# A change to a kernel

A Trainium2 kernel in raw Bass. Each change is traced through the code before it is run; then its result is given, and at the end why.

## The inputs

From the reference program:

~~~python
kernel_name = 'mk_gnn_preln_d4_gnn_r8_a297b7'
~~~

The reference program's inputs, by name, type and shape:

~~~text
x: float32 [6250, 128]
src: int32 [106250]
dst: int32 [106250]
edge_attr_128: float32 [106250, 128]
edge_attr_64: float32 [106250, 64]
L0_gnn_We: float32 [64, 128]
L0_gnn_be: float32 [128]
L0_gnn_W1: float32 [128, 128]
L0_gnn_b1: float32 [128]
L0_gnn_W2: float32 [128, 128]
L0_gnn_b2: float32 [128]
L0_gnn_gamma: float32 [128]
L0_gnn_beta: float32 [128]
L0_gnn_eps: float32 []
L1_gnn_W: float32 [128, 256]
L1_gnn_b: float32 [128]
L2_gnn_W_l: float32 [128, 128]
L2_gnn_b_l: float32 [128]
L2_gnn_W_r: float32 [128, 128]
L2_gnn_b_r: float32 [128]
L2_gnn_W_e: float32 [128, 128]
L2_gnn_att: float32 [8, 16]
L2_gnn_b_att: float32 [128]
L2_gnn_W1: float32 [128, 512]
L2_gnn_b1: float32 [512]
L2_gnn_W2: float32 [512, 128]
L2_gnn_b2: float32 [128]
L2_gnn_g1: float32 [128]
L2_gnn_be1: float32 [128]
L2_gnn_g2: float32 [128]
L2_gnn_be2: float32 [128]
L3_gnn_W1: float32 [128, 128]
L3_gnn_att_src1: float32 [4, 32]
L3_gnn_att_dst1: float32 [4, 32]
L3_gnn_b1: float32 [128]
L3_gnn_W2: float32 [128, 128]
L3_gnn_att_src2: float32 [1, 128]
L3_gnn_att_dst2: float32 [1, 128]
L3_gnn_b2: float32 [128]
~~~

## The kernel

This version passes the check below. Parts that the changes do not touch are left out, as marked.

~~~python
from collections import namedtuple
from contextlib import ExitStack
import concourse.bass as bass
import concourse.mybir as mybir
import numpy as np
F32 = mybir.dt.float32
I32 = mybir.dt.int32
ALU = mybir.AluOpType
ACT = mybir.ActivationFunctionType
AX = mybir.AxisListType.X
DVE = mybir.EngineType.DVE
SP = mybir.EngineType.SP
P = 128
D = 128
N = 6250
E = 106250
TPG = 4
GE = TPG * P
# ... lines 19 to 50 left out
class At:
    def __init__(self, i, base, unroll=UNROLL):
        self.i, self.base, self.unroll = i, base, unroll
    def back(self, k):
        return At(self.i, self.base - k, self.unroll)
    def times(self, n, add=0):
        c = n * self.base + add
        return c if self.i is None else self.i * (n * self.unroll) + c
    def uses(self, slots, n=1):
        c = n * (self.base // slots + 1)
        return c if self.i is None else self.i * (n * (self.unroll // slots)) + c
    def nth(self, j=1, n=1):
        c = n * (self.base // 2) + j
        return c if self.i is None else self.i * n + c
    def slot(self, slots):
        return self.base % slots
    def exists(self):
        return self.i is not None or 0 <= self.base < G
    def batch(self):
        c = self.base // BATCH
        return c if self.i is None else self.i * (self.unroll // BATCH) + c
    def half(self):
        return self.base // BATCH % 2
    def closes(self, place):
        return self.exists() and self.base % BATCH == place
def within(nc, i, low, high):
    return nc.s_assert_within(i, low, high, skip_runtime_bounds_check_because="the loop's own bounds")
def sweep(nc, eng, first, steady, steady_end, last, emit):
    rounds = (steady_end + 1 - steady) // UNROLL
    for s in range(first, steady):
        emit(At(None, s))
    with eng.Fori(0, rounds) as i:
        i = within(nc, i, 0, rounds - 1)
        for j in range(UNROLL):
            emit(At(i, steady + j))
    for s in range(steady + rounds * UNROLL, last + 1):
        emit(At(None, s))
def sweep16(nc, eng, last, emit, first=AROUND):
    rounds = (G - first) // AROUND
    for t in range(first):
        emit(At(None, t, AROUND))
    with eng.Fori(0, rounds) as i:
        i = within(nc, i, 0, rounds - 1)
        for j in range(AROUND):
            emit(At(i, first + j, AROUND))
    for t in range(G, last + 1):
        emit(At(None, t, AROUND))
def chunk_of(t, off):
    n = t.base - off
    c = At(t.i, n // STEPS - BEHIND, AROUND // STEPS)
# ... lines 101 to 114 left out
def chunks(nc, eng, stages):
# ... lines 116 to 119 left out
    together(At(None, 0, 2))
    together(At(None, 1, 2), At(None, 2, 2))
    rounds = (CH - 3) // 2
    with eng.Fori(0, rounds) as i:
        i = within(nc, i, 0, rounds - 1)
        together(At(i, 3, 2), At(i, 4, 2))
def skewed(nc, eng, parts, stages):
    order = sorted(stages, key=lambda stage: (stage[1], -stage[0]))
# ... lines 128 to 133 left out
    for n in range(first):
        together(At(None, n, 2))
    with eng.Fori(0, rounds) as i:
        i = within(nc, i, 0, rounds - 1)
        together(At(i, first, 2))
        together(At(i, first + 1, 2))
    for n in range(first + 2 * rounds, CH + parts - 1):
        together(At(None, n, 2))
def wait_past(eng, sem, at, n, add):
    v = at.times(n, add)
    if at.i is not None or v > 0:
        eng.wait_ge(sem, v)
# ... lines 146 to 200 left out
        last = pe.transpose(out(b), source(b), ident[0:rows, 0:rows])
    return last
def piece(b):
    return slice(b * P, (b + 1) * P)
def node_phase(nc, name, ctx):
    def tile(part, shape, dt=F32):
        return ctx.enter_context(nc.sbuf_tensor(f"{name}_{part}", shape, dt))[:]
    return tile
def first_phase(nc, io, sb):
# ... lines 210 to 213 left out
    loads = [
# ... lines 215 to 219 left out
        (sb.L0_We, io.L0_We), (sb.L0_W1, io.L0_W1), (sb.L0_W2, io.L0_W2),
# ... lines 221 to 235 left out
        def tile(name, shape, dt=F32):
            return ctx.enter_context(nc.sbuf_tensor(f"setup_{name}", shape, dt))[:]
# ... lines 238 to 240 left out
        before = tile("before", [P, T], I32)
# ... lines 242 to 260 left out
        psum = sb.psum
        norm = LayerNorm(tile, "ln", s.ln, s.root)
        h = tile("h", [P, 2, TPG, D])
        bank = [psum[:, 6 + k, :] for k in range(2)]
# ... lines 265 to 406 left out
def edge_sweep(nc, io, sb, layer, narrow):
    W, WINDOWS = (NARROW, 1) if narrow else (P, TPG)
    AHEAD = 4 if narrow else 2
    H = {0: 0, 1: 1, 2: 8, 3: 4, 4: 1}[layer]
    soft = layer >= 2
    attr = {0: io.ea64T, 2: io.ea128T}.get(layer)
# ... lines 413 to 418 left out
    names = "onehot distance edge_term term_read relued scattered window_copied window_T order".split()
    if soft:
        names += ("onehotT_psum onehotT leaky logits logits_lane running lanes maxima_psum factor_log factor "
                  "factor_psum factor_copied shifted weights message").split()
    keeps = narrow and layer == 0
    s = sems(nc, phase, *names, "rel", gathered=8, attr=AHEAD, dst_rows=AHEAD, starts=AHEAD, onehot_out=8)
    rows_read = s.message if soft else s.term_read if layer == 0 else s.scattered
    with ExitStack() as ctx:
        def tile(name, shape, dt=F32):
            return ctx.enter_context(nc.sbuf_tensor(f"{phase}_{name}", shape, dt))[:]
        rel = sb.rel_group
        rows = tile("rows", [P, 8, TPG, width])
        onehot = tile("onehot", [P, 8, TPG, W])
        window = tile("window", [W, WINDOWS, D + H])
        if attr is not None:
            attrs = tile("attrs", [attr.shape[0], AHEAD, GE])
# ... lines 435 to 437 left out
        if layer == 2:
            distance = tile("distance", [P, TPG, W])
            one = tile("one", [P, 1])
            growth = tile("growth", [H, 2])
            relued = tile("relued", [P, 2, TPG, D])
        if soft:
            onehotT = tile("onehotT", [W, 2, GE])
            dst_rows = tile("dst_rows", [W, AHEAD, WINDOWS, dst_width])
            starts = tile("seg_starts", [H, AHEAD, GE + 1])
# ... lines 447 to 454 left out
        TERMS = 2 if narrow else 1
        term_bank = [sb.psum[:, k % TERMS, :] for k in range(2)]
# ... lines 457 to 465 left out
        with nc.Block() as block:
            @block.sync
            def _(sp):
                def store_onehot(g):
                    sp.wait_ge(s.onehot, g.times(1, 1))
                    sp.dma_start(io.onehots[bass.ds(g.times(1), 1)].rearrange("a p n -> (a p) n"),
                                 onehot[:, g.slot(8)].rearrange("p t w -> p (t w)")).then_inc(s.onehot_out[g.slot(8)], 16)
                def load(g):
# ... lines 474 to 476 left out
                    if layer != 1:
                        wait_past(sp, s.edge_term, g, 1, 1 - AHEAD)
                    if attr is not None:
                        sp.dma_start(attrs[:, g.slot(AHEAD), :], attr[:, bass.ds(g.times(GE), GE)]).then_inc(s.attr[g.slot(AHEAD)], 16)
                    if soft:
# ... lines 482 to 484 left out
                        for t in range(WINDOWS):
                            sp.dma_start(dst_rows[:, g.slot(AHEAD), t, :], dst_table[bass.ds(at[t], W), :]).then_inc(s.dst_rows[g.slot(AHEAD)], 16)
                        wait_past(sp, s.lanes, g, 1, 1 - AHEAD)
                        sp.dma_start(starts[:, g.slot(AHEAD), :],
                                     io.starts[0:1, bass.ds(g.times(GE), GE + 1)].rearrange("a n -> (a n)").partition_broadcast(H)).then_inc(s.starts[g.slot(AHEAD)], 16)
# ... lines 490 to 492 left out
                if keeps:
                    for g in range(G - 3, G):
                        store_onehot(At(None, g))
# ... lines 496 to 507 left out
            def _(act):
                def step(t):
                    g = t
                    if g.exists() and soft:
                        act.wait_ge(s.onehotT_psum, g.times(1, 1))
                        wait_past(act, s.edge_term, g, 1, -1)
                        act.activation(onehotT[:, g.slot(2)], onehotT_bank, ACT.Copy).then_inc(s.onehotT, 1)
                    g = t.back(3)
                    if g.exists() and soft:
                        act.wait_ge(s.shifted, g.times(1, 1))
                        wait_past(act, s.scattered, g, 1, -1)
                        act.activation(message[:, g.slot(2), :, D:D + H], shifted[:, g.slot(2)], ACT.Exp).then_inc(s.weights, 1)
                    g = t.back(4)
                    if g.exists():
                        act.wait_ge(s.scattered, g.times(1, 1))
# ... lines 523 to 525 left out
                    if g.exists() and layer == 0:
                        act.wait_ge(s.term_read, g.times(1, 1))
                        wait_past(act, s.scattered, g, 1, -1)
                        act.activation(message[:, g.slot(2)], term[:, g.slot(2)], ACT.Relu).then_inc(s.relued, 1)
# ... lines 530 to 535 left out
                    g = At(t.i, t.base + 1)
                    if g.exists() and layer == 2:
                        if g.base == 0:
                            act.wait_ge(s.order, FIRST)
                        wait_past(act, s.onehot, g, 1, 0)
                        wait_past(act, s.scattered, g, 1, -7)
# ... lines 542 to 547 left out
                        act.activation(onehot[:, g.slot(8)], distance, ACT.Relu, scale=-1.0, bias=one).then_inc(s.onehot, 1)
# ... lines 549 to 560 left out
                    if g.exists() and layer == 2:
                        act.wait_ge(s.edge_term, g.times(1, 1))
                        wait_past(act, s.term_read, g, 1, -1)
                        act.activation(relued[:, g.slot(2)].rearrange("p t n -> p (t n)"), term_bank[g.slot(2)], ACT.Relu, scale=0.8).then_inc(s.relued, 1)
# ... lines 565 to 568 left out
            def _(pe):
                def step(t):
# ... lines 571 to 578 left out
                    if g.exists() and soft:
                        pe.wait_ge(s.onehot, g.times(1, 1))
                        wait_past(pe, s.onehotT, g, 1, 0)
                        settle(pe)
                        for k in range(TPG):
                            last = pe.transpose(onehotT_bank[:, piece(k)], onehot[:, g.slot(8), k], sb.ident)
                        last.then_inc(s.onehotT_psum, 1)
                    g = t.back(4)
                    if g.exists():
                        wait_past(pe, s.window_copied, g, 1, 0)
                        pe.wait_ge(s.onehot, g.times(1, 1))
                        if soft:
                            pe.wait_ge(s.message, g.times(1, 1))
                        elif layer == 0:
                            pe.wait_ge(s.relued, g.times(1, 1))
                        else:
                            pe.wait_ge(s.gathered[g.slot(8)], g.uses(8, 16 * TPG))
                        for k in range(TPG):
                            what = rows[:, g.slot(8), k, :] if layer == 1 else message[:, g.slot(2), k, :]
                            last = pe.matmul(window_bank[:, 0 if narrow else k, :], onehot[:, g.slot(8), k], what,
                                             start=not narrow or k == 0, stop=not narrow or k == TPG - 1)
                        last.then_inc(s.scattered, 1)
                    g = t
                    if g.exists() and layer != 1:
                        wait_past(pe, s.term_read, g, 1, 1 - TERMS)
                        if attr is not None:
                            pe.wait_ge(s.attr[g.slot(AHEAD)], g.uses(AHEAD, 16))
                        if layer == 2:
                            pe.wait_ge(s.gathered[g.slot(8)], g.uses(8, 16 * TPG))
                        if soft:
                            pe.wait_ge(s.dst_rows[g.slot(AHEAD)], g.uses(AHEAD, 16 * WINDOWS))
                            pe.wait_ge(s.onehotT, g.times(1, 1))
                        for k in range(TPG):
                            out = term_bank[g.slot(2)][:, k * TERM:(k + 1) * TERM]
                            if attr is not None:
                                last = pe.matmul(out, attrs[:, g.slot(AHEAD), piece(k)], sb.L0_We if layer == 0 else sb.L2_We,
# ... lines 615 to 617 left out
                            if soft:
                                last = pe.matmul(out, onehotT[:, g.slot(2), piece(k)],
                                                 dst_rows[:, g.slot(AHEAD), 0 if narrow else k, dst_width - TERM:dst_width],
                                                 start=attr is None, stop=True)
                        last.then_inc(s.edge_term, 1)
# ... lines 623 to 647 left out
            def _(v):
# ... lines 649 to 669 left out
                def step(t):
# ... lines 671 to 691 left out
                    def onehots(g):
                        wait_past(v, s.scattered, g, 1, -7)
                        if keeps and g.base >= 8:
                            v.wait_ge(s.onehot_out[g.slot(8)], g.back(8).uses(8, 16))
                        v.tensor_tensor(onehot[:, g.slot(8)], sb.iota[:, 0:W].unsqueeze(1).broadcast_to([P, TPG, W]),
                                        rel[:, bass.ds(g.times(TPG), TPG)].unsqueeze(2).broadcast_to([P, TPG, W]), ALU.is_equal).then_inc(s.onehot, 1)
                    g = t.back(3)
                    if g.exists() and soft:
                        v.wait_ge(s.factor_psum, g.times(1, 1))
                        wait_past(v, s.weights, g, 1, -1)
                        v.tensor_tensor(shifted[:, g.slot(2)], logits[:, g.slot(2)], maxima_bank.rearrange("p (t h) -> p t h", t=TPG),
                                        ALU.subtract).then_inc(s.shifted, 1)
                    if At(t.i, t.base + 1).exists() and layer != 2:
                        onehots(At(t.i, t.base + 1))
# ... lines 706 to 709 left out
                    if g.exists() and layer == 0:
                        v.wait_ge(s.edge_term, g.times(1, 1))
                        v.wait_ge(s.gathered[g.slot(8)], g.uses(8, 16 * TPG))
                        wait_past(v, s.relued, g, 1, -1)
                        v.tensor_tensor(term[:, g.slot(2)], term_bank[g.slot(2)].rearrange("p (t n) -> p t n", t=TPG), rows[:, g.slot(8)], ALU.add).then_inc(s.term_read, 1)
                    if g.exists() and soft and layer != 2:
                        v.wait_ge(s.edge_term, g.times(1, 1))
                        v.wait_ge(s.gathered[g.slot(8)], g.uses(8, 16 * TPG))
                        wait_past(v, s.logits, g, 1, 0)
                        v.tensor_tensor(linear, term_bank[g.slot(2)][:, 0:TPG * H].rearrange("p (t h) -> p t h", t=TPG),
                                        rows[:, g.slot(8), :, D:D + H], ALU.add).then_inc(s.term_read, 1)
                    g = t.back(2)
                    if g.exists() and soft:
                        v.wait_ge(s.logits_lane, g.times(1, 1))
                        v.wait_ge(s.starts[g.slot(AHEAD)], g.uses(AHEAD, 16))
                        wait_past(v, s.factor_log, g, 1, 0)
                        before = running[:, 1 - g.slot(2), GE - 1:GE]
                        v.tensor_tensor_scan(running[:, g.slot(2)], starts[:, g.slot(AHEAD), 0:GE], lane_bank[0:H], before,
                                             ALU.add, ALU.max).then_inc(s.running, 1)
                    g = t.back(1)
                    if g.exists() and layer == 2:
                        v.wait_ge(s.relued, g.times(1, 1))
                        wait_past(v, s.logits, g, 1, -1)
                        v.scalar_tensor_tensor(term[:, g.slot(2)], term_bank[g.slot(2)].rearrange("p (t n) -> p t n", t=TPG), 0.2, relued[:, g.slot(2)],
                                               ALU.mult, ALU.add).then_inc(s.term_read, 1)
                    if g.exists() and soft and layer != 2:
                        v.wait_ge(s.term_read, g.times(1, 1))
# ... lines 737 to 739 left out
                    if g.exists() and soft:
                        v.wait_ge(s.running, g.times(1, 1))
                        wait_past(v, s.maxima_psum, g, 1, -1)
                        v.tensor_tensor_scan(maxima[:, g.slot(2), ::-1], starts[:, g.slot(AHEAD), GE:0:-1], running[:, g.slot(2), ::-1],
                                             NEG, ALU.add, ALU.max).then_inc(s.lanes, 1)
                    g = t.back(3)
                    if g.exists() and soft:
                        v.wait_ge(s.weights, g.times(1, 1))
                        wait_past(v, s.scattered, g, 1, -1)
# ... lines 749 to 752 left out
                    if g.exists() and soft and layer != 2:
                        v.wait_ge(s.lanes, g.times(1, 1))
                        wait_past(v, s.factor, g, 1, -1)
                        v.tensor_scalar(factor_log[:, g.slot(2):g.slot(2) + 1], running[:, 1 - g.slot(2), GE - 1:GE], maxima[:, g.slot(2), 0:1], 0.0,
                                        ALU.subtract, ALU.min).then_inc(s.factor_log, 1)
                    g = t.back(1)
                    if g.exists() and layer == 2:
                        v.wait_ge(s.term_read, g.times(1, 1))
                        v.tensor_tensor(term[:, g.slot(2)], term[:, g.slot(2)], sb.L2_att.unsqueeze(1).broadcast_to([P, TPG, D]), ALU.mult).then_inc(s.leaky, 1)
                    if g.exists() and layer == 2:
                        v.wait_ge(s.leaky, g.times(1, 1))
                        wait_past(v, s.shifted, g, 1, -1)
                        v.tensor_reduce(logits[:, g.slot(2)], term[:, g.slot(2)].rearrange("p t (h c) -> p t h c", h=H), AX, ALU.add).then_inc(s.logits, 1)
                if not narrow:
                    v.wait_ge(s.rel, 16)
                sweep(nc, v, -1, 7, G - 2, G + 4, step)
    phase_end(nc, s)
class MlpNodes:
    def __init__(self, nc, io, sb, tile, banks):
        self.io, self.sb = io, sb
        self.up_bank, self.down_bank = banks
        self.s = sems(nc, "nodes0", "scale", "mean_var", "var", "root", "rstd", "bn_scale", "bn_shift", in_=2, up=2, mid=2, down=2, out=2, stats=2)
        self.one_eps = tile("one_eps", [P, 1])
        self.h_in = tile("h_in", [P, 2, CN])
        self.mid = tile("mid", [P, 2, CN])
        self.stat = tile("stat", [P, NCH, 6])
        self.mean_var = tile("mean_var", [P, 2])
        self.std = tile("std", [P, 1])
    def combine(self, v, c):
        k, s = c.slot(2), self.s
        freed(v, s.up, c)
        v.scalar_tensor_tensor(self.h_in[:, k], self.sb.hT[:, chunk_nodes(c)], self.one_eps, self.sb.sums[:, chunk_nodes(c)],
                               ALU.mult, ALU.add).then_inc(s.in_[k], 1)
    def up(self, pe, c, t):
        k, s = c.slot(2), self.s
        pe.wait_ge(s.in_[k], c.nth())
        passed(pe, s.mid, c)
        settle(pe)
        pe.matmul(self.up_bank[:, 0:CN], self.sb.L0_W1, self.h_in[:, k], start=True, stop=True).then_inc(s.up[k], 1)
    def relu(self, act, c, t):
        k, s = c.slot(2), self.s
        act.wait_ge(s.up[k], c.nth())
        freed(act, s.down, c)
        act.activation(self.mid[:, k], self.up_bank[:, 0:CN], ACT.Relu, bias=self.sb.L0_b1).then_inc(s.mid[k], 1)
    def down(self, pe, c, t):
        k, s = c.slot(2), self.s
        pe.wait_ge(s.mid[k], c.nth())
        passed(pe, s.out, c)
        settle(pe)
        pe.matmul(self.down_bank[:, 0:CN], self.sb.L0_W2, self.mid[:, k], start=True, stop=True).then_inc(s.down[k], 1)
    def out(self, act, c, t):
        k, s = c.slot(2), self.s
        act.wait_ge(s.down[k], c.nth())
        act.wait_ge(s.in_[k], c.nth())
        settle(act)
        act.activation(self.sb.sums[:, chunk_nodes(c)], self.down_bank[:, 0:CN], ACT.Identity, bias=self.sb.L0_b2).then_inc(s.out[k], 1)
    def statistics(self, v, c, t):
        k, s = c.slot(2), self.s
        v.wait_ge(s.out[k], c.nth())
        passed(v, s.out, c)
        settle(v)
        v.bn_stats(self.stat[:, bass.ds(c.times(1), 1), :].rearrange("p c s -> p (c s)"), self.sb.sums[:, bass.ds(c.times(SN), SN)]).then_inc(s.stats[k], 1)
    def batch_norm(self, v):
        s, sb = self.s, self.sb
        v.wait_ge(s.stats[0], NCH - NCH // 2)
        v.wait_ge(s.stats[1], NCH // 2)
        v.bn_aggr(self.mean_var, self.stat.rearrange("p c s -> p (c s)")).then_inc(s.mean_var, 1)
        v.wait_ge(s.mean_var, 1)
        v.tensor_scalar(self.std, self.mean_var[:, 1:2], LN_EPS, None, ALU.add).then_inc(s.var, 1)
        v.wait_ge(s.root, 1)
        v.reciprocal(self.std, self.std).then_inc(s.rstd, 1)
        v.wait_ge(s.rstd, 1)
        v.tensor_tensor(sb.bn_scale, self.std, sb.L0_gamma, ALU.mult).then_inc(s.bn_scale, 1)
        v.wait_ge(s.bn_scale, 1)
        v.tensor_tensor(sb.bn_shift, sb.bn_scale, self.mean_var[:, 0:1], ALU.mult).then_inc(s.bn_shift, 1)
        v.wait_ge(s.bn_shift, 1)
        v.tensor_tensor(sb.bn_shift, sb.L0_beta, sb.bn_shift, ALU.subtract).then_inc(s.bn_shift, 1)
    def take_root(self, act):
        act.wait_ge(self.s.var, 1)
        act.activation(self.std, self.std, ACT.Sqrt).then_inc(self.s.root, 1)
# ... lines 833 to 839 stand in the diff
        def tile(name, shape, dt=F32):
# ... lines 841 to 847 stand in the diff
        nodes = MlpNodes(nc, io, sb, tile, [sb.psum[:, k, :] for k in (2, 3)])
        with nc.Block() as block:
            @block.sync
            def _(sp):
# ... lines 852 to 858 stand in the diff
                                 onehot[:, g.slot(8)].rearrange("p t w -> p (t w)")).then_inc(s.onehot_out[g.slot(8)], 16)
                def step(t):
                    if t.back(3).exists():
# ... lines 862 to 867 stand in the diff
            @block.gpsimd
            def _(pool):
                for g in range(G):
                    k = g % AROUND
                    if g >= AROUND:
                        pool.wait_ge(s.term_read, g + 1 - AROUND)
                    for t in range(TPG):
                        pool.indirect_dma_start(rows[:, k, t, :], None, io.table0[0:NCH * CN],
                                                bass.IndirectOffsetOnAxis(sb.sources[:, g * TPG + t:g * TPG + t + 1], 0)).then_inc(s.gathered[k], 16)
            @block.scalar
            def _(act):
                def step(t):
                    g = t.back(1)
                    if g.exists():
                        act.wait_ge(s.term_read, g.times(1, 1))
                        act.activation(term[:, g.slot(4)], term[:, g.slot(4)], ACT.Relu).then_inc(s.relued, 1)
                    node_steps(act, t, (2, nodes.relu), (4, nodes.out))
                sweep16(nc, act, LAST, step, 4 * AROUND)
                nodes.take_root(act)
            @block.tensor
# ... lines 888 to 896 stand in the diff
                    pe.wait_ge(s.onehot, g.times(1, 1))
                    pe.wait_ge(s.relued, g.times(1, 1))
                    wait_past(pe, s.order, g, 1, -1)
                    settle(pe)
# ... lines 901 to 906 stand in the diff
                    if t.back(3).exists():
                        scatter(t.back(3))
                    node_steps(pe, t, (1, nodes.up), (3, nodes.down))
                sweep16(nc, pe, LAST, step, 4 * AROUND)
            @block.vector
            def _(v):
                v.tensor_scalar(nodes.one_eps, sb.L0_eps, 1.0, None, ALU.add).then_inc(nodes.s.scale, 1)
                v.memset(sb.sums, 0.0).then_inc(s.cleared, 1)
                v.wait_ge(s.cleared, 1)
                v.wait_ge(nodes.s.scale, 1)
                loaded = {}
                def column(t, g):
                    if t.i is None:
                        _, at = nc.values_load_multi_w_load_instructions(sb.window_row[0:1, bass.ds(g.times(TPG), 1)], engines=[DVE], min_val=0, max_val=N,
                                                                         skip_runtime_bounds_check_because=BOUND)
                        return at[0]
                    if t.base % BATCH == 0:
                        row = sb.window_row[0:1, bass.ds(g.times(TPG), BATCH * TPG)].rearrange("a (g t) -> a g t", t=TPG)[:, :, 0]
                        _, at = nc.values_load_multi_w_load_instructions(row, engines=[DVE], min_val=0, max_val=N,
                                                                         skip_runtime_bounds_check_because=BOUND)
                        for k in range(BATCH):
                            loaded[t.base + k] = at[k]
                    return loaded[t.base]
                def onehots(g):
                    if g.back(8).exists():
                        v.wait_ge(s.scattered, g.back(8).times(1, 1))
                        v.wait_ge(s.onehot_out[g.slot(8)], g.back(8).uses(8, 16))
                    v.tensor_tensor(onehot[:, g.slot(8)], sb.iota[:, 0:W].unsqueeze(1).broadcast_to([P, TPG, W]),
                                    sb.rel_group[:, bass.ds(g.times(TPG), TPG)].unsqueeze(2).broadcast_to([P, TPG, W]), ALU.is_equal).then_inc(s.onehot, 1)
                def add_rows(g):
                    v.wait_ge(s.edge_term, g.times(1, 1))
                    v.wait_ge(s.gathered[g.slot(AROUND)], g.uses(AROUND, 16 * TPG))
                    wait_past(v, s.scattered, g, 1, -3)
                    v.tensor_tensor(term[:, g.slot(4)], term_bank[g.slot(4)].rearrange("p (t n) -> p t n", t=TPG), rows[:, g.slot(AROUND)], ALU.add).then_inc(s.term_read, 1)
                def add(t, g):
                    columns = sb.sums[:, bass.ds(column(t, g), W)]
                    v.wait_ge(s.scattered, g.times(1, 1))
                    wait_past(v, s.order, g, 1, 0)
                    v.tensor_tensor(columns, columns, window[g.slot(2)], ALU.add).then_inc(s.order, 1)
                def combine(v, c, t):
                    g = t.back(STEPS + 1)
                    if t.i is None and g.base >= G:
                        g = At(None, G - 1, AROUND)
                    v.wait_ge(s.order, g.times(1, 1))
                    nodes.combine(v, c)
                def step(t):
                    if t.exists():
                        onehots(t)
                        add_rows(t)
                    if t.back(4).exists():
                        add(t, t.back(4))
                    node_steps(v, t, (0, combine), (5, nodes.statistics))
                sweep16(nc, v, LAST, step, 4 * AROUND)
                nodes.batch_norm(v)
    phase_end(nc, tuple(s) + tuple(nodes.s))
class MeanNodes:
    def __init__(self, nc, io, sb, tile, banks):
        self.io, self.sb = io, sb
        self.own_bank, self.sum_bank, self.flip_bank, self.proj_bank = banks
        self.s = sems(nc, "nodes1", staged=2, products=2, degree=2, alone=2, inverse=2, mean=2, own=2, summed=2, x_new=2,
                      stats=2, mean_var=2, var=2, root=2, rstd=2, shift=2, h=2, flipped=2, kept=2, copied=2, proj=2, rows=2, stored=2)
        self.h_in = tile("h_in", [P, 2, CN])
        self.sum_in = tile("sum_in", [P, 2, CN])
        self.degree_in = sb.rel_group[0:1, 0:2 * CN].rearrange("p (k n) -> p k n", k=2)
        self.degree = tile("degree", [P, 2, CB])
        self.alone = tile("alone", [P, 2, CB])
        self.inverse = tile("inverse", [P, 2, CB])
        self.mean = tile("mean", [P, 2, CB, D])
        self.stat = tile("stat", [P, 2, CB, 6])
        self.mean_var = tile("mean_var", [P, 2, CB, 2])
        self.std = tile("std", [P, 2, CB])
        self.rstd = tile("rstd", [P, 2, CB])
        self.shift = tile("shift", [P, 2, CB])
        self.h = tile("h", [P, 2, CB, D])
        self.h_out = tile("h_out", [P, 2, CN])
        self.rows = tile("node_rows", [P, 2, CB, 2 * D])
        self.bias_own = self.own_bank[:, 0:CN].rearrange("p (b f) -> p b f", b=CB)
        self.own_sum = self.own_bank[:, CN:2 * CN].rearrange("p (b f) -> p b f", b=CB)
        self.sums = self.sum_bank[:, 0:CN].rearrange("p (b f) -> p b f", b=CB)
        self.degrees = self.sum_bank[:, CN:CN + CB]
        self.proj = self.proj_bank.rearrange("p (b f) -> p b f", b=CB)
    def stage(self, act, c):
# ... lines 989 to 995 left out
        k, s, sb = c.slot(2), self.s, self.sb
# ... lines 997 to 1102 left out
        k, s, io = c.slot(2), self.s, self.io
# ... lines 1104 to 1109 left out
def sum_sweep(nc, io, sb):
    W, DSTS, ONEHOTS = NARROW, 4, 8
    phase = "sum1"
    names = "cleared matched flat scattered order replicated origin targets".split()
    s = sems(nc, phase, *names, gathered=AROUND, onehot=ONEHOTS, onehotT_out=2, dst=DSTS)
    LAST = STEPS * (NCH - 1 + BEHIND) + 14
    with ExitStack() as ctx:
        def tile(name, shape, dt=F32):
            return ctx.enter_context(nc.sbuf_tensor(f"{phase}_{name}", shape, dt))[:]
        rows = tile("rows", [P, AROUND, TPG, D + 1])
        onehot = tile("onehot", [P, ONEHOTS, TPG, W])
# ... lines 1121 to 1123 left out
        same = tile("same", [W, 2, GE])
# ... lines 1125 to 1131 left out
        with nc.Block() as block:
            @block.sync
            def _(sp):
                def load_onehot(g):
                    k = g.slot(ONEHOTS)
                    wait_past(sp, s.scattered, g, 1, 1 - ONEHOTS)
                    sp.dma_start(onehot[:, k].rearrange("p t w -> p (t w)"),
                                 io.onehots[bass.ds(g.times(1), 1)].rearrange("a p n -> (a p) n")).then_inc(s.onehot[k], 16)
# ... lines 1140 to 1168 left out
            def _(pool):
                for g in range(G):
                    k = g % AROUND
                    if g >= AROUND:
                        pool.wait_ge(s.scattered, g + 1 - AROUND)
# ... lines 1174 to 1177 left out
            def _(act):
                def stage(act, c, t):
                    g = t.back(LAG + 2)
                    if t.i is None and g.base >= G:
                        g = At(None, G - 1, AROUND)
                    act.wait_ge(s.order, g.times(ORDER, ORDER))
                    nodes.stage(act, c)
                def step(t):
                    if t.exists():
# ... lines 1187 to 1189 left out
                        if t.back(AROUND).exists():
                            act.wait_ge(s.scattered, t.back(AROUND).times(1, 1))
# ... lines 1192 to 1196 left out
            def _(pe):
                def scatter(g):
                    k, q = g.slot(AROUND), g.slot(2)
                    pe.wait_ge(s.onehot[g.slot(ONEHOTS)], g.uses(ONEHOTS, 16))
# ... lines 1201 to 1204 left out
                    for b in range(TPG):
                        pe.matmul(window[q], rows[:, g.slot(AROUND), b, 0:D], onehot[:, g.slot(ONEHOTS), b], start=b == 0, stop=b == TPG - 1)
                    pe.matmul(degrees[q], counts[:, k:k + 1], sb.ident[0:W, 0:W], start=True, stop=True).then_inc(s.scattered, 1)
# ... lines 1208 to 1213 left out
            def _(v):
                v.memset(sb.sums, 0.0).then_inc(s.cleared, 1)
                v.memset(sb.weight_sums[0:1], 0.0).then_inc(s.cleared, 1)
                v.wait_ge(s.cleared, 2)
# ... lines 1218 to 1237 left out
                def add(t, g):
                    at, q = column(t, g), g.slot(2)
                    v.wait_ge(s.scattered, g.times(1, 1))
# ... lines 1241 to 1255 left out
        self.io, self.sb, self.last = io, sb, layer == 4
# ... lines 1257 to 1344 left out
        k, s, io = c.slot(2), self.s, self.io
# ... lines 1346 to 1370 left out
def soft_sweep(nc, io, sb, layer):
    H = {2: 8, 3: 4, 4: 1}[layer]
    L, W = H * BATCH, NARROW
# ... lines 1374 to 1378 left out
    AHEAD = 4
    DST = AHEAD if full else BATCH
# ... lines 1381 to 1383 left out
    names = ("order cleared starts_in cont_in rows_T rows_out edge_term z leaky src_out logits lanes_out running backward fend carry_psum carry shift init_psum init maxima "
             "shifted factor_log weights_lane factor spread weights_T weights_out factor_psum factor_out columns message "
             "scattered window_copied window_T").split()
    s = sems(nc, phase, *names, gathered=AROUND, attr=AHEAD, dst_rows=DST, onehotT=4, onehot=4)
    with ExitStack() as ctx:
        def tile(name, shape, dt=F32):
            return ctx.enter_context(nc.sbuf_tensor(f"{phase}_{name}", shape, dt))[:]
        rows = tile("rows", [P, AROUND, TPG, width])
        onehot = tile("onehot", [P, 4, TPG, W])
# ... lines 1393 to 1397 left out
        weights = tile("weights", [P, 2, TPG, L])
# ... lines 1399 to 1407 left out
        if full:
            attrs = tile("attrs", [P, AHEAD, GE])
            dst_rows = tile("dst_rows", [2 * W, AHEAD, D])
# ... lines 1411 to 1416 left out
        term_bank = sb.psum[:, 0, :]
# ... lines 1418 to 1430 left out
        def added(act, t):
            g = t.back(LAG + 2)
            if t.i is None and g.base >= G:
                g = At(None, G - 1, AROUND)
            act.wait_ge(s.order, g.times(ORDER, ORDER))
        def side(g):
            return slice(g.slot(2) * W, g.slot(2) * W + W)
        def pair(g):
            return g.slot(8) // 2
        with nc.Block() as block:
            @block.sync
            def _(sp):
                def load_first(g):
                    k = g.slot(AHEAD)
                    wait_past(sp, s.edge_term, g, 1, 1 - AHEAD)
                    if full:
                        sp.dma_start(attrs[:, k], io.ea128T[:, bass.ds(g.times(GE), GE)]).then_inc(s.attr[k], 16)
# ... lines 1448 to 1452 left out
                    if full:
                        sp.dma_start(dst_rows[side(g), k], dst_table[bass.ds(at[0], W), :]).then_inc(s.dst_rows[k], 16)
                    else:
                        if g.base == 0 and g.i is None:
                            sp.wait_ge(s.cleared, CLEARED)
                        j = g.slot(BATCH)
                        sp.dma_start(dst_cols[side(g), j // 2, j::BATCH], dst_table[bass.ds(at[0], W), dst_width - H:dst_width],
                                     allow_slow_non_contiguous=True).then_inc(s.dst_rows[j], 16)
                def load_starts(g):
                    if g.back(BATCH).exists():
                        sp.wait_ge(s.backward, g.back(BATCH).uses(BATCH))
                    else:
                        sp.wait_ge(s.cleared, CLEARED)
# ... lines 1466 to 1470 left out
                def load_onehot(g):
                    k = g.slot(4)
                    wait_past(sp, s.scattered, g, 1, -3)
                    sp.dma_start(onehot[:, k].rearrange("p t w -> p (t w)"),
                                 io.onehots[bass.ds(g.times(1), 1)].rearrange("a p n -> (a p) n")).then_inc(s.onehot[k], 16)
# ... lines 1476 to 1499 left out
            def _(act):
                def take_sources(g):
                    for j in range(BATCH):
                        x = At(g.i, g.base + j, AROUND)
# ... lines 1504 to 1510 left out
                def step(t):
# ... lines 1512 to 1514 left out
                    if g.closes(0):
                        q = g.half()
                        act.wait_ge(s.weights_T, g.uses(BATCH))
                        if not full and g.back(2 * BATCH).exists():
                            act.wait_ge(s.scattered, g.back(BATCH).times(1))
                        act.activation(weights[:, q].rearrange("p t l -> p (t l)"), weights_bank, ACT.Copy).then_inc(s.weights_out, 1)
                    g = t.back(LAG)
                    if g.exists() and full:
                        act.wait_ge(s.weights_out, g.uses(BATCH))
                        wait_past(act, s.scattered, g, 1, -1)
                        j = g.slot(BATCH)
                        act.activation(message[:, g.slot(2), :, D:D + H], weights[:, g.half(), :, j::BATCH], ACT.Copy).then_inc(s.columns, 1)
# ... lines 1527 to 1532 left out
                    if g.exists() and full:
                        act.wait_ge(s.scattered, g.times(1, 1))
# ... lines 1535 to 1558 left out
            def _(pe):
                def edge_terms(g):
                    k = g.slot(AHEAD)
                    pe.wait_ge(s.gathered[g.slot(AROUND)], g.uses(AROUND, 16 * TPG))
                    wait_past(pe, s.rows_out, g, 1, 0)
                    settle(pe)
                    for b in range(TPG):
                        last = pe.transpose(rows_bank[:, piece(b)], rows[:, g.slot(AROUND), b, :], sb.ident)
                    last.then_inc(s.rows_T, 1)
                    wait_past(pe, s.z, g, 1, 0)
                    pe.wait_ge(s.attr[k], g.uses(AHEAD, 16))
                    pe.wait_ge(s.dst_rows[k], g.uses(AHEAD, 16))
                    pe.wait_ge(s.onehotT[pair(g)], g.uses(8, 16))
                    pe.matmul(term_bank, sb.L2_We, attrs[:, k], start=True, stop=False)
                    pe.matmul(term_bank, dst_rows[side(g), k], onehotT[side(g), pair(g)], start=False, stop=True).then_inc(s.edge_term, 1)
# ... lines 1574 to 1579 left out
                def dst_logits(g):
# ... lines 1581 to 1588 left out
                    pe.matmul(lane_bank[g.half()], dst_cols[:, j // 2], onehotT[:, pair(g)], start=j == 1, stop=False).then_inc(s.edge_term, 2)
# ... lines 1590 to 1595 left out
                def scatter(g):
                    k = g.slot(4)
                    wait_past(pe, s.window_copied, g, 1, 0)
                    pe.wait_ge(s.onehot[k], g.uses(4, 16))
                    pe.wait_ge(s.columns, g.times(1, 1))
                    pe.wait_ge(s.message, g.times(1, 1))
                    for b in range(TPG):
                        last = pe.matmul(window_bank, onehot[:, k, b], message[:, g.slot(2), b, :], start=b == 0, stop=b == TPG - 1)
                    last.then_inc(s.scattered, 1)
                def scatter_T(g):
# ... lines 1606 to 1608 left out
                    pe.wait_ge(s.onehot[k], g.uses(4, 16))
                    pe.wait_ge(s.weights_out, g.uses(BATCH))
                    settle(pe)
                    for b in range(TPG):
                        pe.matmul(bank[0:H, P:P + W], weights[:, q, b, j::BATCH], onehot[:, k, b], start=b == 0, stop=b == TPG - 1)
                    pe.wait_ge(s.message, g.times(1, 1))
                    settle(pe)
                    for b in range(TPG):
                        last = pe.matmul(bank[:, 0:W], message[:, g.slot(4), b, :], onehot[:, k, b], start=b == 0, stop=b == TPG - 1)
                    last.then_inc(s.scattered, 1)
# ... lines 1619 to 1624 left out
                def step(t):
                    if t.exists():
                        (edge_terms if full else dst_logits)(t)
# ... lines 1628 to 1666 left out
            def _(v):
                v.memset(sb.sums, 0.0).then_inc(s.cleared, 1)
                v.memset(sb.weight_sums[0:H], 0.0).then_inc(s.cleared, 1)
                v.memset(starts[:, GE:GE + 1], 0.0).then_inc(s.cleared, 1)
                v.memset(carry[:, 0:1], 0.0).then_inc(s.cleared, 1)
                if not full:
                    v.memset(dst_cols, 0.0).then_inc(s.cleared, 1)
                v.wait_ge(s.cleared, CLEARED)
# ... lines 1675 to 1687 left out
                def add(t, g):
# ... lines 1689 to 1696 left out
                    v.wait_ge(s.window_T if full else s.scattered, g.times(1, 1))
# ... lines 1698 to 1742 left out
                def weigh(g):
                    j = g.slot(BATCH)
                    v.wait_ge(s.weights_out, g.uses(BATCH))
                    wait_past(v, s.scattered, g, 1, -1 if full else -3)
# ... lines 1747 to 1750 left out
                def step(t):
# ... lines 1752 to 1770 left out
                    if g.exists() and full:
                        v.wait_ge(s.edge_term, g.times(1, 1))
                        v.wait_ge(s.rows_out, g.times(1, 1))
                        v.tensor_tensor(z[:, g.slot(2)], term_bank, z[:, g.slot(2)], ALU.add).then_inc(s.z, 1)
# ... lines 1775 to 1848 left out
def norm1_phase(nc, io, sb, name="norm1"):
# ... lines 1850 to 2042 left out
def ffn_phase(nc, io, sb, name="ffn"):
# ... lines 2044 to 2344 left out
def build(nc, io):
    def dram(name, shape):
        return nc.dram_tensor(name, shape, F32, kind="Internal").ap()
    io = named(
        **io,
        starts=dram("segment_starts", (1, EP + 1)), cont=dram("segment_goes_on", (1, EP)),
        rel_tile=dram("rel_tile", (P, T)), lane_starts=dram("lane_starts", (G // BATCH, 8 * BATCH, GE)), lane_cont=dram("lane_cont", (G // BATCH, 8 * BATCH, GE)),
        onehots=dram("onehots", (G, P, TPG * NARROW)), onehotsT=dram("onehotsT", (G, NARROW, GE)),
        table0=dram("table0", (NP, D)), table1=dram("table1", (NP, D + 1)),
# ... lines 2354 to 2357 left out
    with ExitStack() as ctx:
        def tile(name, shape, dt=F32):
            return ctx.enter_context(nc.sbuf_tensor(name, shape, dt))[:]
        sb = named(
# ... lines 2362 to 2370 left out
            L0_We=tile("L0_We", [64, D]), L0_W1=tile("L0_W1", [P, D]), L0_W2=tile("L0_W2", [P, D]),
# ... lines 2372 to 2382 left out
            psum=ctx.enter_context(nc.psum_tensor("psum", [P, 8, GE], F32))[:],
# ... lines 2384 to 2390 left out
def laid_out(a):
# ... lines 2392 to 2399 left out
    row = lambda x: np.asarray(x).reshape(-1)
# ... lines 2401 to 2403 left out
    return {
# ... lines 2405 to 2416 left out
        "ea64T": pad_rows(np.asarray(a["edge_attr_64"]), EP).T,
# ... lines 2418 to 2422 left out
        "L0_We": a["L0_gnn_We"], "L0_W1": a["L0_gnn_W1"], "L0_W2": a["L0_gnn_W2"],
# ... lines 2424 to 2439 left out
    arrays, io = {}, {}
# ... lines 2441 to 2443 left out
        io[name] = nc.dram_tensor(f"in_{name}", value.shape, mybir.dt.from_np(value.dtype), kind="ExternalInput").ap()
# ... lines 2445 to 2448 left out
~~~

## The check

Each version is built for the chip and then run in the instruction-level simulator with its race detector on. The run must end, and the outputs must be finite and agree with the reference within bounds. A version can fail by a data race, a semaphore race, a deadlock, NaN or inf, wrong values, a read of memory that it has not written, or a refusal by the build. The simulator fills memory that was never written with NaN and refuses most reads of bytes that still belong to an earlier tile.

## Change 1, to the kernel above

~~~diff
--- before.py
+++ after.py
@@ -833,7 +833,7 @@
 def term_sweep(nc, io, sb):
     W, AHEAD = NARROW, 8
     phase = "term0"
-    names = "cleared onehot edge_term term_read relued scattered order".split()
+    names = "cleared onehot edge_term term_read relued scattered order weights".split()
     s = sems(nc, phase, *names, gathered=AROUND, attr=AHEAD, onehot_out=8)
     LAST = STEPS * (NCH - 1 + BEHIND) + 8
     with ExitStack() as ctx:
@@ -841,7 +841,9 @@
             return ctx.enter_context(nc.sbuf_tensor(f"{phase}_{name}", shape, dt))[:]
         rows = tile("rows", [P, AROUND, TPG, D])
         onehot = tile("onehot", [P, 8, TPG, W])
-        attrs = tile("attrs", [64, AHEAD, GE])
+        attrs = tile("attrs", [P, AHEAD, GE // 2])
+        We = tile("We", [P, D])
+        halves = (slice(0, 64), slice(64, P))
         term = tile("term", [P, 4, TPG, D])
         term_bank = [sb.psum[:, k, :] for k in (0, 1, 6, 7)]
         window = [sb.psum[:, 4 + k, 0:W] for k in range(2)]
@@ -852,7 +854,8 @@
                 def load_attrs(g):
                     k = g.slot(AHEAD)
                     wait_past(sp, s.edge_term, g, 1, 1 - AHEAD)
-                    sp.dma_start(attrs[:, k, :], io.ea64T[:, bass.ds(g.times(GE), GE)]).then_inc(s.attr[k], 16)
+                    for h in range(2):
+                        sp.dma_start(attrs[halves[h], k, :], io.ea64T[:, bass.ds(g.times(GE, h * (GE // 2)), GE // 2)]).then_inc(s.attr[k], 16)
                 def store_onehot(g):
                     sp.wait_ge(s.onehot, g.times(1, 1))
                     sp.dma_start(io.onehots[bass.ds(g.times(1), 1)].rearrange("a p n -> (a p) n"),
@@ -862,6 +865,8 @@
                         store_onehot(t.back(3))
                     if t.exists():
                         load_attrs(t)
+                for h in range(2):
+                    sp.dma_start(We[halves[h]], io.L0_We).then_inc(s.weights, 16)
                 sweep16(nc, sp, G + 3, step, AROUND)
                 for k in range(8):
                     sp.wait_ge(s.onehot_out[k], 16 * (G // 8))
@@ -888,9 +893,10 @@
             def _(pe):
                 def edge_terms(g):
                     wait_past(pe, s.term_read, g, 1, -3)
-                    pe.wait_ge(s.attr[g.slot(AHEAD)], g.uses(AHEAD, 16))
-                    for b in range(TPG):
-                        last = pe.matmul(term_bank[g.slot(4)][:, piece(b)], attrs[:, g.slot(AHEAD), piece(b)], sb.L0_We, start=True, stop=True)
+                    pe.wait_ge(s.attr[g.slot(AHEAD)], g.uses(AHEAD, 32))
+                    for b in range(TPG // 2):
+                        for h in range(2):
+                            last = pe.matmul(term_bank[g.slot(4)][:, piece(2 * h + b)], attrs[halves[h], g.slot(AHEAD), piece(b)], We[halves[h]], start=True, stop=True)
                     last.then_inc(s.edge_term, 1)
                 def scatter(g):
                     q = g.slot(2)
@@ -901,6 +907,7 @@
                     for b in range(TPG):
                         last = pe.matmul(window[q], term[:, g.slot(4), b, :], onehot[:, g.slot(8), b], start=b == 0, stop=b == TPG - 1)
                     last.then_inc(s.scattered, 1)
+                pe.wait_ge(s.weights, 32)
                 def step(t):
                     if t.exists():
                         edge_terms(t)
~~~

### Trace

1. The diff, hunk by hunk.
   - Names: a semaphore `weights` is added to `term0`.
   - Tiles: `attrs` goes from `[64, 8, 512]` to `[128, 8, 256]`. `We` `[P, D]` is new, and `halves` names partitions 0-63 and 64-127.
   - `load_attrs`: two DMAs replace one, both on `s.attr[k]`.
   - Sync prologue: two DMAs of `io.L0_We` into the halves of `We`, on `s.weights`.
   - `edge_terms`: the wait becomes `g.uses(AHEAD, 32)`. Four matmuls run in the order b, then h, into `term_bank[g.slot(4)]` (banks 0, 1, 6, 7), with operands in `halves[h]`.
   - PE prologue: `pe.wait_ge(s.weights, 32)`.

2. Space. `attrs` took 8 * 512 * 4 = 16384 bytes on each partition and now takes 8 * 256 * 4 = 8192. `We` adds 128 * 4 = 512. The sum falls by 7680 bytes, so the phase needs less SBUF than before.

3. Who writes `We` before its first read? The two loads each fill 64 partitions from `io.L0_We`. Its SBUF form is `tile("L0_We", [64, D])`, and it is loaded by the pair `(sb.L0_We, io.L0_We)`, so the shapes are 64 x 128 on both sides. Each load adds 16 and PE waits for 32 before its sweep. The Trainium skill's DMA page says that only the full count means the data has landed. Here 32 is the total of both loads, and neither can supply more than 16. All 128 partitions are therefore written before the first matmul. The sync engine issues these loads before its sweep and waits for nothing first, so no cycle arises.

4. Does each column go to the right place? `g.times(GE, h * (GE // 2))` is 512g + 256h. For g=0 the halves start at 0 and 256. In the loop `times` returns `self.i * (n * self.unroll) + c`, with the added 256h inside `c`, so a middle group has the same offset. Within a half, `piece(b)` for b=0,1 is columns 0-127 and 128-255, so the edges start at 256h + 128b. The output piece is 2h+b, starting at 256h + 128b. The four outputs 0, 2, 1, 3 cover the bank's 512 fp32 columns once each. For the last group G-1 the read ends at 512G, the same end as the old load. The numbers are right if the matmuls act independently.

5. Semaphore counts on `attr`. Slot k=0, g=0: `uses(8, 32)` = 32, met by exactly two DMAs. At g=8 it is 64. Could g=8's loads help meet g=0's wait? They are issued only after `wait_past(sp, s.edge_term, g, 1, 1 - AHEAD)`, which for g=8 is edge_term >= 1, and that increment comes from g=0's last matmul, after PE passed its wait. For g=23 it is edge_term >= 16, so group 15 of slot 7 is done. For G-1 the same distance holds. In the loop, AROUND is divided by 8 in `uses`, as the earlier call required with 16. At most one use of a slot is in flight, and both of its DMAs must complete to reach the value waited for. The doubled count closes against the doubled increment.

6. Is a half of `attrs` overwritten while a matmul still reads it? The increment sits on `last`, which is b=1, h=1. The tensor engine page states that matmuls start and end in program order, including those on different tiles, so a single increment on the last covers the other three. The buffer reuse is ordered, and so is the Vector read of the term bank after edge_term.

7. Operand legality. Stationary `attrs[halves[h], slot, piece(b)]` is [64, 128], and moving `We[halves[h]]` is [64, 128]. Both start at partition 0 for h=0 and at 64 for h=1. The output has 128 partitions and 128 columns, 512 bytes inside a 2 KiB bank. Start partition 64 is a legal row position, and the operands agree on it.

8. Accumulation bits. Each matmul has `start=True, stop=True` and there is one per output piece. The second clears bits over the whole bank, not data, and nothing later adds without `start`. The cleared bits lose nothing.

9. What does the new order of matmuls do to the bank? For g=0, slot 0, bank 0:
   - b=0, h=0: rows 0-63, columns 0-127 of bank 0.
   - b=0, h=1: rows 64-127, columns 256-383 of bank 0.
   - b=1, h=0: rows 0-63, columns 128-255 of bank 0.
   - b=1, h=1: rows 64-127, columns 384-511 of bank 0.

   The old code read `attrs[:, ...]` with 64 partitions from 0, so all four matmuls used one row tile. Now neighbours alternate between two row tiles and all write 128 partitions, meaning all four quadrants of one bank.

10. Does anything separate neighbours? Between them stands no wait, no `settle(pe)` and no semaphore increment; only `last.then_inc(s.edge_term, 1)` follows. Does program order suffice? The tensor engine page says that matmuls on different row groups run concurrently, starting about 4 ns apart. The PSUM page says that different row tiles may not access one bank at the same time and that software must synchronise them. It reports a collision error for two such writes in one bank and quadrant at 4 or more fp32 columns. These have 128. Ordered completion does not prevent their streams from overlapping, and disjoint columns do not help, because the conflict is per bank and quadrant. The question remains open against the code and ends in a fault.

11. Does this occur on every group? At g=5 the slot is 1 (bank 1), at g=6 slot 2 (bank 6); every group has the same three neighbouring changes of row tile inside a single bank. The neighbouring group's matmuls are in another bank, so the handover between groups adds nothing. `scatter` writes banks 4 and 5, and the node matmuls write banks 2 and 3.

12. Weighing. The loads, counts, layout and first writes close. The one fault is two row tiles writing the same PSUM bank with nothing ordering them. It is present from the first group of `term0` on every schedule. The values would be finite and right in a model that runs matmuls one by one, so the failure expected is the race detector's report of a PSUM bank conflict. The remaining doubt is whether the detector follows row tiles within one engine.

Verdict before the run: it fails with a data race (chance of passing: 17 in 100).

### Result

The version failed with a data race.

~~~text
PsumBankConflict: PSUM bank conflict (core 0): PE WRITE(psum) and the earlier PE WRITE(psum) both use PSUM bank 0, partitions 0-31, and nothing orders them: the earlier instruction is PE instruction #56 and engine PE is only synchronized with PE instructions through #55. PSUM collision: two Tensor Engine matmuls from different row tiles (stationary operands at SBUF partitions 0 and 64, tiling mode 64x128) write the same PSUM bank quadrant (partitions 0-127 and 0-127) without ordering. The PE array runs different row tiles of one tiling mode concurrently; on trn2 this is NRT error 1004 (PSUM_COLLISION) at 4 or more fp32 columns per matmul and silently wrong sums at 1-2 columns.
Prior Instruction I-4096 :  PE Matmult wait:S[term0_attr0]>=32 out=[dt.float32@psum_set:[[4096, 128], [1, 128]]] in=[dt.float32@term0_We_set:[[128, 64], [1, 128]], dt.float32@term0_attrs_set:[[2048, 64], [1, 128]]] start_tensor_calc=True stop_tensor_calc=True tile_size=(64, 128) tile_position=(0, 0) 
Current Instruction I-4097 :  PE Matmult out=[dt.float32@psum_set+256:[[4096, 128], [1, 128]]] in=[dt.float32@term0_We_set+8192:[[128, 64], [1, 128]], dt.float32@term0_attrs_set+131072:[[2048, 64], [1, 128]]] start_tensor_calc=True stop_tensor_calc=True tile_size=(64, 128) tile_position=(64, 0) 
~~~

## Trying a fix

Steps 9 and 10 found it: #56 (I-4096) is b=0, h=0 from partition 0, I-4097 its h=1 neighbour from partition 64, both in bank 0. Each row tile needs its own bank, so the halves can still overlap; ordering them would serialise the tiles.

~~~diff
--- before.py
+++ after.py
@@ -846,5 +846,7 @@
         halves = (slice(0, 64), slice(64, P))
         term = tile("term", [P, 4, TPG, D])
-        term_bank = [sb.psum[:, k, :] for k in (0, 1, 6, 7)]
+        term_bank = [sb.psum[:, k:k + 2, 0:GE // 2] for k in (0, 6)]
+        def halved(a):
+            return a.rearrange("p t n -> p (t n)").rearrange("p (h n) -> p h n", h=2)
         window = [sb.psum[:, 4 + k, 0:W] for k in range(2)]
         nodes = MlpNodes(nc, io, sb, tile, [sb.psum[:, k, :] for k in (2, 3)])
@@ -893,9 +895,9 @@
             def _(pe):
                 def edge_terms(g):
-                    wait_past(pe, s.term_read, g, 1, -3)
+                    wait_past(pe, s.term_read, g, 1, -1)
                     pe.wait_ge(s.attr[g.slot(AHEAD)], g.uses(AHEAD, 32))
                     for b in range(TPG // 2):
                         for h in range(2):
-                            last = pe.matmul(term_bank[g.slot(4)][:, piece(2 * h + b)], attrs[halves[h], g.slot(AHEAD), piece(b)], We[halves[h]], start=True, stop=True)
+                            last = pe.matmul(term_bank[g.slot(2)][:, h, piece(b)], attrs[halves[h], g.slot(AHEAD), piece(b)], We[halves[h]], start=True, stop=True)
                     last.then_inc(s.edge_term, 1)
                 def scatter(g):
@@ -945,5 +947,5 @@
                     v.wait_ge(s.gathered[g.slot(AROUND)], g.uses(AROUND, 16 * TPG))
                     wait_past(v, s.scattered, g, 1, -3)
-                    v.tensor_tensor(term[:, g.slot(4)], term_bank[g.slot(4)].rearrange("p (t n) -> p t n", t=TPG), rows[:, g.slot(AROUND)], ALU.add).then_inc(s.term_read, 1)
+                    v.tensor_tensor(halved(term[:, g.slot(4)]), term_bank[g.slot(2)], halved(rows[:, g.slot(AROUND)]), ALU.add).then_inc(s.term_read, 1)
                 def add(t, g):
                     columns = sb.sums[:, bass.ds(column(t, g), W)]
~~~

Row tile 0 now writes only banks 0 and 6, row tile 1 only banks 1 and 7. Two bank pairs replace four slots, so group g waits for term_read g-1, which Vector reaches in step g-2 without needing group g: no cycle. The Vector add reads two half-banks as [128, 2, 256], in the edge order of the halved rows. The risk left is how the build takes that pattern and whether a further fault stood behind the first. Chance of passing: 85 in 100.

The patched version passed the check.

The run bears out the cause: with each row half in banks of its own, the check passes; the patched version was not run on a chip. The patch cures the fault and keeps neighbouring halves free to overlap. It gives up depth: two bank pairs replace four banks, so Tensor can be two groups ahead of the Vector reads, where it could be four. No other printed place needs the same mending. That the stricter wait closes no cycle rests also on `node_steps`, whose lines are left out; the passing run met no deadlock.

## Why change 1 failed

The rule is in the Trainium skill's PSUM page: different row tiles may not write one bank and quadrant at the same time, and software must order them. Before the change every edge-term matmul read its operands from partition 0, so all were one row tile and queue order was enough. A chip would meet the fault too: each matmul has 128 fp32 columns, and the PSUM page measured error 1004 at 4 or more.

The trace in hindsight. The verdict before the run was right. Steps 9 and 10 decided it, predicting the very pair in the message: bank 0, columns from 0 and from 256, with nothing between. Step 6 held that ordered completion makes one increment on the last matmul enough, and step 10 rightly kept that apart from overlap in time.



Step 12's doubt, "whether the detector follows row tiles within one engine", is settled: it does. Steps 2 to 5 concern the space, the loads and their counts. The failing run stopped before it could test them in full; the patched version keeps those lines, except the output pieces of step 4, and passed.

To carry over. When a change splits matmuls between row tiles, with operands that start at different SBUF partitions such as 0 and 64, list the PSUM bank and quadrants of each pair that nothing orders: two row tiles of one tiling mode in one bank and quadrant need ordering, or banks of their own, even with disjoint columns and completion in program order.
